# A change to a kernel

A Trainium2 kernel in Tile for eight cores. Each change is traced through the code before it is run; then its result is given, and at the end why.

## The inputs

From the reference program:

~~~python
kernel_name = 'mk_vit_tower_d1_tok_img4096_r4_60071d'
~~~

The reference program's inputs, by name, type and shape, before any split over the cores:

~~~text
x: bfloat16 [16, 128, 64, 2]
L0_tok_log_dt: bfloat16 [128]
L0_tok_B: bfloat16 [128, 64, 2]
L0_tok_inv_A_real: bfloat16 [128, 64]
L0_tok_A_imag: bfloat16 [128, 64]
L0_attn_wq: bfloat16 [4096, 1024]
L0_attn_wk: bfloat16 [1024, 1024]
L0_attn_wv: bfloat16 [1024, 1024]
L0_attn_wo: bfloat16 [1024, 4096]
L0_ffn_W: bfloat16 [1024, 1024]
L0_ffn_bias: bfloat16 [1024]
L0_ffn_A: bfloat16 [16, 16, 1024]
L0_ffn_Bf: bfloat16 [16, 1024, 16]
L0_ffn_coeffs: bfloat16 [16]
L0_ffn_scales: bfloat16 [16]
~~~

## The kernel

This version passes the check below.

~~~python
import math
from contextlib import ExitStack
import numpy as np
from concourse import mybir
from concourse.libnrt import CoreAddress
from concourse.replica_groups import get_dma_mask_from_physical, logical_to_physical_core_id
F32 = mybir.dt.float32
BF = mybir.dt.bfloat16
I32 = mybir.dt.int32
I16 = mybir.dt.int16
ACT = mybir.ActivationFunctionType
ALU = mybir.AluOpType
AX = mybir.AxisListType
ET = mybir.EngineType
R8 = ("core_a", "core_b", "hbm")
GROUPS = [list(range(8))]
MAGIC = 12582912.0
TURN = 4294967296.0
NK = 18
def input_shard_spec():
    return {
        "x": (None, R8, None, None),
        "L0_tok_log_dt": (R8,),
        "L0_tok_B": (R8, None, None),
        "L0_tok_inv_A_real": (R8, None),
        "L0_tok_A_imag": (R8, None),
        "L0_attn_wq": (R8, None),
        "L0_attn_wk": (R8, None),
        "L0_attn_wv": (R8, None),
        "L0_attn_wo": (R8, None),
        "L0_ffn_W": (R8, None),
        "L0_ffn_Bf": (None, R8, None),
    }
def _to_rank0(arm):
    rank = arm.logical % 8
    phys = [logical_to_physical_core_id(arm.logical - rank + r, arm.node_id_4) for r in range(8)]
    masks = [get_dma_mask_from_physical(p, phys[0]) for p in phys]
    return rank, CoreAddress.from_physical(phys[0]), masks
def _consts():
    p = np.arange(128)
    im = p >= 64
    inv = 1.0 / 10000.0 ** (np.arange(0, 128, 2, dtype=np.float64) / 128)
    ang = np.arange(128)[None, :] * inv[p % 64][:, None]
    f = np.zeros((128, 256), np.float32)
    f[:, 0:128] = np.cos(ang).T
    f[:, 128:256] = (np.sin(ang) * np.where(p < 64, -1.0, 1.0)[:, None]).T
    m = np.where(np.arange(128)[None, :] <= p[:, None], 0.0, -1e30).astype(np.float32)
    def q(t):
        return np.int64(t * TURN).astype(np.uint32).view(np.int32)
    k = np.concatenate([128 * np.arange(8), 128 * np.arange(8), [1, 1]])
    c = np.zeros((128, 76), np.int32)
    c[:, 0:7] = np.arange(7)
    c[:, 7:25] = k
    c[:, 25:33] = q(0.25)
    c[:64, 41] = q(0.25)
    c[64:, 42] = q(0.75)
    c[:, 43] = np.where(im, q(0.5), q(0.25)) + (2 << 16)
    g = c.view(np.float32)
    g[:, 44:62] = np.concatenate([128.0 * np.arange(8), [4, 8, 16, 32, 64, 96], np.arange(4)])
    g[:, 70] = np.where(im, 0.0, -1.0)
    g[:, 71] = np.where(im, 1.0, 0.0)
    g[:, 72] = 1e-5
    g[:, 73] = 1.0
    g[:, 74] = -0.5
    return f, c, m
def kernel(tc, ins, outs):
    nc = tc.nc
    ctx = ExitStack()
    V, S, G, T = nc.vector, nc.scalar, nc.gpsimd, nc.tensor
    out = outs[0]
    cf_np, ci_np, cm_np = _consts()
    cf_d = nc.inline_tensor(cf_np, name="cst_f")
    ci_d = nc.inline_tensor(ci_np, name="cst_i")
    with tc.sbuf_pool(name="const", bufs=1) as cp, tc.sbuf_pool(
        name="work", bufs=2
    ) as wp, tc.sbuf_pool(name="nat", bufs=7) as np_, tc.psum_pool(name="mm", bufs=4) as pmm, tc.psum_pool(
        name="sc", bufs=2
    ) as psc, tc.psum_pool(name="tr", bufs=2) as ptr:
        cf = cp.tile([128, 256], F32, name="cf")
        cb = cp.tile([128, 256], BF, name="cb")
        ci = cp.tile([128, 76], I32, name="ci")
        cif = ci[:].bitcast(F32)
        ident = cb[:, 0:128]
        ones = cb[:, 128:256]
        eps = cif[:, 72:73]
        cmask = cp.tile([128, 128], F32, name="cmask")
        wv_all = cp.tile([128, 8, 8, 128], BF, name="wv_all")
        wk_all = cp.tile([128, 8, 8, 128], BF, name="wk_all")
        wq_all = [cp.tile([128, 8, 8, 128], BF, name=f"wq_all{j}") for j in range(4)]
        wo_all = [cp.tile([128, 8, 8, 128], BF, name="wo_all0")]
        xT = cp.tile([128, 8, 2, 8, 16], BF, name="xT")
        shared = [wv_all, wk_all, *wq_all, *wo_all, xT]
        bias_b = cp.tile([128, 1024], BF, name="bias_b")
        early = tc.sbuf_pool(name="early", bufs=1)
        ep = early.__enter__()
        ctx.enter_context(tc.manual_schedule(engines={ET.PE, ET.Activation, ET.DVE, ET.Pool, ET.SP}))
        ld_b = ep.tile([128, 16], BF, name="ld_b")
        prm_b = ep.tile([16, 4, 2, 64], BF, name="prm_b")
        xn = ep.tile([128, 2, 128], BF, name="xn")
        nat = {}
        def load_nat(name, ap, eng=nc.sync):
            if name not in nat:
                nat[name] = np_.tile([128, 1024], BF, name="nat")
            eng.dma_start(out=nat[name][:], in_=ap)
        for name in ("wv", "wk"):
            nat[name] = np_.tile([128, 1024], BF, name="nat")
        def load_a(i, nm, eng):
            eng.dma_start(out=prm_b[:, i], in_=ins[nm][:, :].unsqueeze(1).to_broadcast([16, 2, 64]))
        nc.sync.dma_start(out=ld_b[:], in_=ins["L0_tok_log_dt"][:].partition_broadcast(128))
        V.memset(ident, 0.0)
        G.affine_select(
            out=ident, in_=ident, compare_op=ALU.not_equal, fill=1.0, base=0, pattern=[[-1, 128]], channel_multiplier=1
        )
        V.memset(ones, 1.0 / 1024)
        load_a(1, "L0_tok_A_imag", nc.sync)
        load_a(0, "L0_tok_inv_A_real", nc.sync)
        nc.sync.dma_start(out=ci[:], in_=ci_d[:, :])
        load_nat("wk", ins["L0_attn_wk"][:, :])
        nc.sync.dma_start(
            out=prm_b[:, 2:4].rearrange("h a b n -> h (a b n)").rearrange("h (a f) -> h a f", a=2),
            in_=ins["L0_tok_B"][:, :, :].rearrange("h n r -> h (n r)").unsqueeze(1).to_broadcast([16, 2, 128]),
        )
        xrow = ins["x"][:, :, :, :].rearrange("c h n r -> (c h) (n r)").rearrange("(t p) f -> p t f", p=128)
        for t in range(2):
            nc.sync.dma_start(out=xn[:, t], in_=xrow[:, t])
        load_nat("wv", ins["L0_attn_wv"][:, :])
        for j in range(4):
            load_nat(f"wq{j}", ins["L0_attn_wq"][j * 128 : (j + 1) * 128, :])
        for j in range(4):
            load_nat(f"wo{j}", ins["L0_attn_wo"][:, j * 1024 : (j + 1) * 1024])
        snds = {}
        wkp = []
        msum = ep.tile([128, 128], BF, name="msum")
        def centre_sum(name):
            dst = snds[name] = np_.tile([128, 1024], BF, name="snd")
            nm = snds[name + "m"] = wp.tile([128, 1], F32, name="nmean")
            S.activation(dst[:], nat[name][:], ACT.Copy, scale=-1.0 / 1024, accum_out=nm[:])
        def centre(name, eng=V):
            w = nat[name]
            eng.tensor_scalar(w[:], w[:], snds[name + "m"][:], None, op0=ALU.add)
        def flip(name, pool=ptr):
            p = snds[name + "p"] = pool.tile([128, 1024], BF, name={ptr: "tr", pmm: "mm", psc: "sc"}[pool])
            for a in range(8):
                T.transpose(p[:, a * 128 : (a + 1) * 128], nat[name][:, a * 128 : (a + 1) * 128], ident)
        def sum_wk():
            p = snds["wks"] = ptr.tile([128, 128], F32, name="tr")
            for a in range(8):
                T.matmul(
                    p[:], lhsT=nat["wk"][:, a * 128 : (a + 1) * 128], rhs=ident, start=a == 0, stop=a == 7
                )
        def flip_wk():
            for q in range(2):
                p = pmm.tile([128, 512], F32, name="mm")
                for i in range(4):
                    a = q * 4 + i
                    o = p[:, i * 128 : (i + 1) * 128]
                    T.matmul(o, lhsT=nat["wk"][:, a * 128 : (a + 1) * 128], rhs=ident, start=True, stop=False)
                    T.matmul(o, lhsT=ones, rhs=msum[:], start=False, stop=True)
                wkp.append(p)
        def evict_wk(q):
            S.activation(snds["wk"][:, q * 512 : (q + 1) * 512], wkp[q][:], ACT.Copy)
        def send_part(name, dst, k, a0, a1):
            d = dst[:, :, a0:a1]
            inc = cc1.remote_dma_broadcast_einops(
                d.rearrange("p r a o -> p r (a o)"), snds[name][:, a0 * 128 : a1 * 128], remote_sem=cc1.sems[k],
                repeat="R p f -> S p R f",
            )
            cc1.wait_inc(cc1.sems[k], inc, acquire=[d])
        def evict(name, eng):
            if name in ("wo1", "wo2", "wo3"):
                snds[name] = nat[name]
            elif name not in snds:
                snds[name] = np_.tile([128, 1024], BF, name="snd")
            p = snds.pop(name + "p")
            if eng is V:
                V.tensor_copy(snds[name][:], p[:])
            else:
                S.activation(snds[name][:], p[:], ACT.Copy)
        def ag(cc, k, dst, src):
            inc = cc.remote_dma_broadcast_einops(
                dst[:].rearrange("p r a o -> p r (a o)"), src[:], remote_sem=cc.sems[k], repeat="R p f -> S p R f"
            )
            cc.wait_inc(cc.sems[k], inc, acquire=[dst[:]])
        cm1 = tc.collective(replica_groups=GROUPS, shared_outs=[t[:] for t in shared], sems=11)
        cc1 = cm1.__enter__()
        sem_of = {"wq0": 3, "wq1": 4, "wq2": 5, "wq3": 6, "wo0": 7}
        dst_of = {"wo0": wo_all[0]}
        dst_of.update({f"wq{j}": wq_all[j] for j in range(4)})
        def send1(name):
            ag(cc1, sem_of[name], dst_of[name], snds.pop(name))
        sm = ep.tile([128, 24, 16], F32, name="sm")
        def s_(i, n=1):
            return sm[:, i] if n == 1 else sm[:, i : i + n]
        dt = s_(0)
        S.activation(dt, ld_b[:], ACT.Exp)
        pt = psc.tile([128, 512], F32, name="sc")
        pb = pmm.tile([128, 512], F32, name="mm")
        def spread(o, lhsT):
            T.matmul(o, lhsT=lhsT, rhs=ident[0:16, 0:16], start=True, stop=True)
        pa_ = ptr.tile([128, 512], F32, name="tr")
        for k, p in ((1, pa_), (0, pt)):
            spread(p[:, 0:16], prm_b[:, k].rearrange("h a n -> h (a n)"))
        bri = prm_b[:, 2:4].rearrange("h a b n -> h (a b n)").rearrange("h (m r) -> h m r", r=2)
        for i, r in enumerate((0, 1, 0)):
            spread(pb[:, i * 16 : (i + 1) * 16], bri[:, :, r])
        ar, prm, t0, t1 = s_(1), s_(2, 4), s_(6), s_(7)
        ai = s_(2)
        Fi = ep.tile([128, 16], I32, name="Fi")
        S.activation(ar, pt[:, 0:16], ACT.Exp)
        V.scalar_tensor_tensor(t0, in0=pa_[:, 0:16], scalar=TURN / (2 * math.pi), in1=dt, op0=ALU.mult, op1=ALU.mult)
        V.tensor_scalar(t1, t0, MAGIC * TURN, MAGIC * TURN, op0=ALU.add, op1=ALU.subtract)
        V.tensor_tensor(Fi[:], t0, t1, op=ALU.subtract)
        S.activation(ai, pa_[:, 0:16], ACT.Copy)
        dar = s_(8)
        V.scalar_tensor_tensor(dar, in0=ar, scalar=-1.0, in1=dt, op0=ALU.mult, op1=ALU.mult)
        sum_wk()
        xri = ep.tile([128, 2, 16, 16, 2], BF, name="xri")
        px = psc.tile([128, 512], F32, name="sc")
        for u in range(2):
            for t in range(2):
                for r in range(2):
                    T.matmul(
                        px[u * 64 : (u + 1) * 64, (r * 2 + t) * 128 : (r * 2 + t + 1) * 128],
                        lhsT=xn[:, t].rearrange("p (m r) -> p m r", r=2)[:, :, r],
                        rhs=ident,
                        start=True,
                        stop=True,
                    )
        FK = ep.tile([128, 7, 16], I32, name="FK")
        pa = ep.tile([128, NK, 16], I32, name="pa")
        qg = ep.tile([128, 18, 16], F32, name="qg")
        qa, ge = qg[:, 0:8], qg[:, 8:14]
        mf = ep.tile([128, 16, 32], F32, name="mf", tag="dm")
        G.tensor_tensor(
            qg[:], dar.unsqueeze(1).to_broadcast([128, 18, 16]),
            cif[:, 44:62].unsqueeze(2).to_broadcast([128, 18, 16]), op=ALU.mult,
        )
        S.activation(mf[:, :, 0:4].rearrange("p h k -> p k h"), qg[:, 14:18], ACT.Exp)
        S.activation(qg[:, 0:14], qg[:, 0:14], ACT.Exp)
        G.tensor_tensor(
            pa[:, 8:16], Fi[:].unsqueeze(1).to_broadcast([128, 8, 16]),
            ci[:, 7:15].unsqueeze(2).to_broadcast([128, 8, 16]), op=ALU.mult,
        )
        G.tensor_tensor(
            pa[:, 16:18], Fi[:].unsqueeze(1).to_broadcast([128, 2, 16]),
            ci[:, 41:43].unsqueeze(2).to_broadcast([128, 2, 16]), op=ALU.add,
        )
        G.tensor_tensor(
            pa[:, 0:8], pa[:, 8:16], ci[:, 25:26].unsqueeze(2).to_broadcast([128, 8, 16]), op=ALU.add
        )
        sq, hs_, ri, pab = s_(9, 2), s_(11), s_(12), s_(13, 2)
        al, be, al2 = s_(15), s_(16), s_(17)
        pcd = s_(18, 2)
        side = [
            lambda: V.tensor_tensor(sq, s_(1, 2), s_(1, 2), op=ALU.mult),
            lambda: V.tensor_tensor(hs_, s_(9), s_(10), op=ALU.add),
            lambda: V.reciprocal(ri, hs_),
            lambda: V.scalar_tensor_tensor(
                sq, in0=s_(1, 2), scalar=2.0, in1=ri.unsqueeze(1).to_broadcast([128, 2, 16]), op0=ALU.mult, op1=ALU.mult
            ),
            lambda: V.tensor_tensor(pab, sq, pb[:, 0:32].rearrange("p (a h) -> p a h", a=2), op=ALU.mult),
            lambda: V.tensor_tensor(pcd, sq, pb[:, 16:48].rearrange("p (a h) -> p a h", a=2), op=ALU.mult),
            lambda: V.tensor_tensor(al, s_(14), s_(13), op=ALU.subtract),
            lambda: V.tensor_tensor(be, s_(18), s_(19), op=ALU.add),
            lambda: V.tensor_copy(al2, al),
        ]
        SIDE = [side[0:1], side[1:2], side[2:3], side[3:4], side[4:5], side[5:7], []]
        FH = ep.tile([128, 7, 16], I16, name="FH")
        ph = ep.tile([128, 128, 8], I32, name="ph")
        ph16 = ph[:].bitcast(I16)
        F32H = FH[:].bitcast(I32)
        V.tensor_copy(FH[:, 0], Fi[:].bitcast(I16).rearrange("p (h t) -> p h t", t=2)[:, :, 1])
        V.tensor_copy(ph16[:, 0], ci[:].bitcast(I16)[:, 87:88].to_broadcast([128, 16]))
        V.tensor_tensor(
            FK[:], Fi[:].unsqueeze(1).to_broadcast([128, 7, 16]),
            ci[:, 0:7].unsqueeze(2).to_broadcast([128, 7, 16]), op=ALU.logical_shift_left,
        )
        for e in range(7):
            k = 1 << e
            V.tensor_tensor(
                ph[:, k : 2 * k], ph[:, 0:k], F32H[:, e].unsqueeze(1).to_broadcast([128, k, 8]), op=ALU.add,
            )
            if e == 0:
                V.tensor_copy(FH[:, 1:7], FK[:, 1:7].bitcast(I16).rearrange("p e (h t) -> p e h t", t=2)[:, :, :, 1])
            for f in SIDE[e]:
                f()
        mb = ep.tile([128, 16, 128], BF, name="mb")
        def grow(e):
            k = 4 << e
            G.tensor_tensor(
                mf[:, :, k : 2 * k], mf[:, :, 0:k], ge[:, e].unsqueeze(2).to_broadcast([128, 16, k]), op=ALU.mult,
            )
        def grow3(hs):
            n = hs.stop - hs.start
            G.tensor_tensor(
                mb[:, hs, 32:128].rearrange("p h (j k) -> p h j k", j=3),
                mf[:, hs].unsqueeze(2).to_broadcast([128, n, 3, 32]),
                ge[:, 3:6, hs].rearrange("p j h -> p h j").unsqueeze(3).to_broadcast([128, n, 3, 32]),
                op=ALU.mult,
            )
        SC = 2 * math.pi / TURN * (1 - 2.0**-22)
        zs = ep.tile([128, NK, 16], F32, name="zs")
        vb = ep.tile([128, 16, 128], BF, name="vb")
        S.activation(zs[:], pa[:], ACT.Sin, scale=SC)
        snds["wk"] = np_.tile([128, 1024], BF, name="snd")
        S.activation(msum[:], snds["wks"][:], ACT.Copy, scale=-1.0)
        def sine(hs):
            S.activation(
                vb[:, hs].rearrange("p h b -> p b h"), ph16[:, :, hs], ACT.Sin, scale=SC * 65536
            )
        sine(slice(0, 8))
        for r in range(2):
            S.activation(
                xri[:, r].rearrange("p h c t -> p c h t"),
                px[:, r * 256 : (r + 1) * 256]
                .rearrange("p (c h) -> p c h", c=16)
                .unsqueeze(3)
                .to_broadcast([128, 16, 16, 2]),
                ACT.Copy,
            )
        zb = ep.tile([128, 2, 8, 16], BF, name="zb")
        for e in range(3):
            grow(e)
            if e == 1:
                G.tensor_tensor(zb[:, 1], zs[:, 8:16], qa, op=ALU.mult)
        X = zs[:, 16:18]
        V.tensor_tensor(X, X, mf[:, :, 1].unsqueeze(1).to_broadcast([128, 2, 16]), op=ALU.mult)
        for f in side[7:]:
            f()
        V.tensor_tensor(zb[:, 0], zs[:, 0:8], qa, op=ALU.mult)
        V.tensor_tensor(X, X, cif[:, 70:72].unsqueeze(2).to_broadcast([128, 2, 16]), op=ALU.add)
        sb = ep.tile([128, 3, 16], BF, name="sb")
        xa, xb = s_(9, 2), s_(11, 2)
        V.tensor_tensor(xb, X, s_(16, 2), op=ALU.mult)
        V.tensor_tensor(xa, X, s_(15, 2), op=ALU.mult)
        V.tensor_tensor(sb[:, 1], s_(11), s_(12), op=ALU.subtract)
        V.tensor_tensor(
            sb[:, 0:3:2], s_(9).unsqueeze(1).to_broadcast([128, 2, 16]), s_(10).unsqueeze(1).to_broadcast([128, 2, 16]),
            op=ALU.add,
        )
        flip("wv", pmm)
        flip_wk()
        flip("wq0", pmm)
        flip("wq1")
        flip("wq2")
        evict_wk(0)
        grow3(slice(0, 8))
        send_part("wk", wk_all, 0, 0, 2)
        grow3(slice(8, 16))
        S.activation(mb[:, :, 0:32], mf[:], ACT.Copy)
        sine(slice(8, 16))
        evict_wk(1)
        wa = ep.tile([128, 4, 8, 16], BF, name="wa")
        for k in range(2):
            V.tensor_tensor(
                wa[:, 2 * k : 2 * k + 2], sb[:, k : k + 2].unsqueeze(2).to_broadcast([128, 2, 8, 16]), zb[:], op=ALU.mult
            )
        Wb = ep.tile([128, 2, 16, 8], BF, name="Wb")
        V.tensor_tensor(Wb[:, 0].rearrange("p h a -> p a h"), wa[:, 0], wa[:, 1], op=ALU.add)
        V.tensor_tensor(Wb[:, 1].rearrange("p h a -> p a h"), wa[:, 2], wa[:, 3], op=ALU.subtract)
        P = ep.tile([128, 2, 16, 16, 8], BF, name="P")
        def product(hs, rs=(0, 1)):
            n = hs.stop - hs.start
            for r in rs:
                V.tensor_tensor(
                    P[:, r, hs].rearrange("p h c a -> p (h c a)"),
                    xri[:, r, hs].rearrange("p h c t -> p (h c) t").unsqueeze(2).to_broadcast([128, n * 16, 4, 2]),
                    Wb[:, r, hs].unsqueeze(2).to_broadcast([128, n, 16, 8]),
                    op=ALU.mult,
                )
        def decay(hs, eng):
            eng.tensor_tensor(vb[:, hs], vb[:, hs], mb[:, hs], op=ALU.mult)
        xs = ep.tile([128, 16, 8, 16], BF, name="xs", tag="dm")
        def kernel_mm(h0, n, pool=pmm):
            pk = pool.tile([128, 512], F32, name="mm" if pool is pmm else "sc")
            for i in range(n):
                h = h0 + i
                for r in range(2):
                    T.matmul(
                        pk[:, i * 128 : (i + 1) * 128],
                        lhsT=vb[:, h, :],
                        rhs=P[:, r, h].rearrange("p c a -> p (c a)"),
                        start=r == 0,
                        stop=r == 1,
                    )
            return pk
        def kernel_out(h0, n, pk, eng):
            o = xs[:, :, :, h0 : h0 + n]
            i_ = pk[:, 0 : n * 128].rearrange("p (h c a) -> p c a h", h=n, a=8)
            if eng is V:
                V.tensor_copy(o, i_)
            else:
                S.activation(o, i_, ACT.Copy)
        decay(slice(11, 14), G)
        product(slice(0, 8))
        decay(slice(0, 8), V)
        product(slice(8, 12))
        decay(slice(8, 11), V)
        product(slice(12, 16))
        decay(slice(14, 16), V)
        flip("wq3", pmm)
        sets = ((0, 4, psc, S), (4, 4, psc, S), (8, 3, pmm, S), (11, 3, psc, V), (14, 2, psc, S))
        pk = [kernel_mm(h0, n, pool) for h0, n, pool, _ in sets]
        for (h0, n, _, e), p in zip(sets, pk):
            kernel_out(h0, n, p, e)
        inc = cc1.remote_dma_broadcast_einops(
            xT[:].rearrange("p r c a h -> p r (c a h)"),
            xs[:].rearrange("p (s c) a h -> p s (c a h)", s=8),
            remote_sem=cc1.sems[1],
            rearrange="R p s f -> s p R f",
        )
        cc1.wait_inc(cc1.sems[1], inc, acquire=[xT[:]])
        send_part("wk", wk_all, 9, 2, 4)
        send_part("wk", wk_all, 8, 4, 8)
        V.memset(cf[:, 0:1], 0.0)
        nc.sync.dma_start(out=cf[:], in_=cf_d[:, :])
        flip("wo0", psc)
        flip("wo1", psc)
        flip("wo2", pmm)
        flip("wo3")
        for nm in ("wq0", "wq1", "wq2", "wq3"):
            evict(nm, V)
        for nm in ("wv", "wo2", "wo0", "wo3"):
            evict(nm, S)
        send_part("wv", wv_all, 2, 0, 4)
        send_part("wv", wv_all, 10, 4, 8)
        send1("wq0")
        early.__exit__(None, None, None)
        late = tc.sbuf_pool(name="late", bufs=1)
        lp = late.__enter__()
        lw = ctx.enter_context(tc.sbuf_pool(name="latew", bufs=2))
        l3 = ctx.enter_context(tc.sbuf_pool(name="late3", bufs=3))
        A_n = lp.tile([128, 2, 1024], BF, name="A_n")
        nc.sync.dma_start(out=A_n[:], in_=ins["L0_ffn_A"][:, :, :].rearrange("(t e) r d -> (e r) t d", t=2))
        load_nat("ww", ins["L0_ffn_W"][:, :])
        nc.sync.dma_start(out=cmask[:], in_=nc.inline_tensor(cm_np, name="cst_m")[:, :])
        nc.sync.dma_start(out=bias_b[:], in_=ins["L0_ffn_bias"][:].partition_broadcast(128))
        Bf_n = lp.tile([128, 16, 16], BF, name="Bf_n")
        nc.sync.dma_start(out=Bf_n[:], in_=ins["L0_ffn_Bf"][:, :, :].rearrange("e o r -> o e r"))
        wer = lp.tile([128, 4], BF, name="wer")
        for t in range(2):
            for i, nm in enumerate(("L0_ffn_coeffs", "L0_ffn_scales")):
                nc.sync.dma_start(
                    out=wer[:, 2 * i + t : 2 * i + t + 1],
                    in_=ins[nm][8 * t : 8 * t + 8].unsqueeze(1).to_broadcast([8, 16]).unsqueeze(2),
                )
        xc = cp.tile([128, 8, 2, 8, 16], BF, name="xc")
        xcf = xc[:].rearrange("p a c r h -> p a (c r h)")
        xsq = lp.tile([128, 2, 8, 128], BF, name="xsq")
        xsum = lp.tile([128, 2, 256], BF, name="xsum")
        Vt = cp.tile([128, 2, 1024], BF, name="Vt")
        x4 = Vt[:, 0, :].rearrange("p (a t) -> p a t", a=4)
        for c in range(2):
            v = [xT[:, :, c, 4 * k : 4 * k + 4, :].rearrange("p r a h -> p a r h") for k in range(2)]
            V.tensor_tensor(
                x4[:, :, c * 128 : (c + 1) * 128].rearrange("p a (r h) -> p a r h", r=8), v[0], v[1], op=ALU.add
            )
        V.tensor_tensor(x4[:, 0:2], x4[:, 0:2], x4[:, 2:4], op=ALU.add)
        V.tensor_tensor(xsum[:, 0], x4[:, 0], x4[:, 1], op=ALU.add)
        evict("wo1", V)
        cosr = cp.tile([128, 2, 128], F32, name="cosr")
        sinr = cp.tile([128, 2, 128], BF, name="sinr")
        cos2 = cosr[:].rearrange("p c s -> p (c s)").unsqueeze(1).to_broadcast([128, 2, 256])
        sin2 = sinr[:].rearrange("p c s -> p (c s)").unsqueeze(1).to_broadcast([128, 2, 256])
        def two(ap):
            return ap.rearrange("p (k t) -> p k t", k=2)
        def project(w, g0):
            p = pmm.tile([128, 512], F32, name="mm")
            for i in range(2):
                for a in range(8):
                    T.matmul(
                        p[:, i * 256 : (i + 1) * 256],
                        lhsT=w[:, g0 + i, a, :],
                        rhs=xcf[:, a, :],
                        start=a == 0,
                        stop=a == 7,
                    )
            return p
        def rope(dst, p):
            rope2(dst, p, rope1(p))
        def rope1(p):
            qs = lw.tile([128, 512], BF, name="qs")
            S.activation(qs[0:64, :], p[64:128, :], ACT.Copy)
            S.activation(qs[64:128, :], p[0:64, :], ACT.Copy)
            return qs
        def rope2(dst, p, qs):
            m1 = lw.tile([128, 512], BF, name="m1")
            V.tensor_tensor(two(m1[:]), two(p[:]), cos2, op=ALU.mult)
            V.tensor_tensor(two(qs[:]), two(qs[:]), sin2, op=ALU.mult)
            G.tensor_tensor(dst, qs[:], m1[:], op=ALU.add)
        Kt = cp.tile([128, 8, 256], BF, name="Kt")
        def kdst(g):
            return Kt[:, g : g + 2, :].rearrange("p g t -> p (g t)")
        PARTS = ((0, 2), (2, 4), (4, 8))
        def keys(i, q, mid=lambda: None):
            if q == 0:
                pk.append(pmm.tile([128, 512], F32, name="mm"))
            for k in range(2):
                for a in range(*PARTS[q]):
                    T.matmul(
                        pk[i][:, k * 256 : (k + 1) * 256],
                        lhsT=wk_all[:, 2 * i + k, a, :],
                        rhs=xT[:, :, :, a, :].rearrange("p r c h -> p c r h"),
                        start=a + k == 0,
                        stop=a == 7 and k == 1,
                    )
                if k == 0:
                    mid()
        pk = []
        keys(0, 0)
        keys(1, 0)
        keys(2, 0)
        keys(3, 0)
        pst = psc.tile([128, 512], F32, name="sc")
        T.matmul(pst[:, 0:256], lhsT=ones, rhs=xsum[:, 0], start=True, stop=True)
        meanb = lp.tile([128, 2, 128], BF, name="meanb")
        S.activation(meanb[:].rearrange("p c t -> p (c t)"), pst[:, 0:256], ACT.Copy)
        for c in range(2):
            V.tensor_tensor(
                xc[:, :, c],
                xT[:, :, c].rearrange("p r a h -> p a r h"),
                meanb[:, c].unsqueeze(1).to_broadcast([128, 8, 128]),
                op=ALU.subtract,
            )
        xcc = [xcf[:, :, c * 128 : (c + 1) * 128] for c in range(2)]
        S.activation(xsq[:, 0], xcc[0], ACT.Square)
        V.tensor_tensor(xsq[:, 1], xcc[1], xcc[1], op=ALU.mult)
        V.tensor_tensor(xsq[:, :, 0:4], xsq[:, :, 0:4], xsq[:, :, 4:8], op=ALU.add)
        V.tensor_tensor(xsq[:, :, 0:2], xsq[:, :, 0:2], xsq[:, :, 2:4], op=ALU.add)
        V.tensor_tensor(xsum[:, 1].rearrange("p (c t) -> p c t", c=2), xsq[:, :, 0], xsq[:, :, 1], op=ALU.add)
        for i in range(4):
            keys(i, 1)
        keys(0, 2)
        keys(1, 2)
        pvar = psc.tile([128, 512], F32, name="sc")
        def variance():
            for c in range(2):
                T.matmul(
                    pvar[:, c : c + 1], lhsT=xsum[:, 1, c * 128 : (c + 1) * 128], rhs=ones[:, 0:1], start=True,
                    stop=True,
                )
        keys(2, 2, variance)
        rT = cp.tile([128, 2], F32, name="rT")
        V.tensor_scalar(rT[:], pvar[:, 0:2], 1e-5, None, op0=ALU.add)
        G.tensor_tensor(rT[:], rT[:], cif[:, 74:75].to_broadcast([128, 2]), op=ALU.pow)
        diag = lp.tile([128, 2, 128], F32, name="diag")
        for c in range(2):
            V.tensor_scalar(diag[:, c], ident, rT[:, c : c + 1], None, op0=ALU.mult)
        ptab = psc.tile([128, 512], F32, name="sc")
        def tables():
            for i in range(2):
                for c in range(2):
                    T.matmul(
                        ptab[:, (2 * i + c) * 128 : (2 * i + c + 1) * 128], lhsT=cf[:, i * 128 : (i + 1) * 128],
                        rhs=diag[:, c], start=True, stop=True,
                    )
        keys(3, 2)
        tables()
        qk = [rope1(pk[0])]
        S.activation(wp.tile([128, 1], F32, name="warm")[:], eps, ACT.Exp)
        V.tensor_copy(cosr[:].rearrange("p c s -> p (c s)"), ptab[:, 0:256])
        S.activation(sinr[:].rearrange("p c s -> p (c s)"), ptab[:, 256:512], ACT.Copy)
        qk.append(rope1(pk[1]))
        rope2(kdst(0), pk[0], qk[0])
        rope2(kdst(2), pk[1], qk[1])
        send1("wq1")
        for i in (2, 3):
            rope(kdst(2 * i), pk[i])
        send1("wq2")
        send1("wq3")
        def lora_centre(t):
            nm = wp.tile([128, 1], F32, name="nmean")
            S.activation(xsq[:, 0].rearrange("p a t -> p (a t)"), A_n[:, t], ACT.Copy, scale=-1.0 / 1024, accum_out=nm[:])
            V.tensor_scalar(A_n[:, t], A_n[:, t], nm[:], None, op0=ALU.add)
        pv_ = {}
        for half in range(2):
            for c in range(2):
                for q in range(2):
                    if half == 0:
                        pv_[c, q] = psc.tile([128, 512], F32, name="sc") if c else ptr.tile([128, 512], F32, name="tr")
                    p = pv_[c, q]
                    for a in range(half * 4, half * 4 + 4):
                        T.matmul(
                            p[:],
                            lhsT=xcf[:, a, c * 128 : (c + 1) * 128],
                            rhs=wv_all[:, q * 4 : q * 4 + 4, a, :],
                            start=a == 0,
                            stop=a == 7,
                        )
                    if half:
                        o = Vt[:, c, q * 512 : (q + 1) * 512]
                        if q:
                            V.tensor_scalar(o, p[:], rT[:, c : c + 1], None, op0=ALU.mult)
                        else:
                            S.activation(o, p[:], ACT.Copy, scale=rT[:, c : c + 1])
                        if c + q == 1:
                            lora_centre(c)
        centre_sum("ww")
        centre("ww")
        attnT = lp.tile([128, 8, 4, 256], BF, name="attnT")
        scl = 1.0 / math.sqrt(128.0)
        units = [(j, g) for j in range(4) for g in (0, 2, 4, 6)]
        N = len(units)
        pq, Qs, PR, SU, PT, PO = {}, {}, {}, {}, {}, {}
        def proj(u):
            j, g = units[u]
            pq[u] = project(wq_all[j], g)
        def rope_a(u):
            pq[u] = pq[u], rope1(pq[u])
        def rope_b(u):
            Qs[u] = l3.tile([128, 512], BF, name="Q")
            rope2(Qs[u][:], *pq.pop(u))
        def ropeq(u):
            Qs[u] = l3.tile([128, 512], BF, name="Q")
            rope(Qs[u][:], pq.pop(u))
        def blk(i, c):
            return slice(i * 256 + c * 128, i * 256 + c * 128 + 128)
        IC = [(i, c) for i in range(2) for c in range(2)]
        def scores(u):
            j, g = units[u]
            ps = psc.tile([128, 512], F32, name="sc")
            Q = Qs.pop(u)
            for i, c in IC:
                T.matmul(
                    ps[:, blk(i, c)],
                    lhsT=Q[:, blk(i, c)],
                    rhs=Kt[:, g + i, c * 128 : (c + 1) * 128],
                    start=True,
                    stop=True,
                )
            return ps
        def softmax(u, ps):
            s = lw.tile([128, 512], F32, name="s")
            mx = l3.tile([128, 4], F32, name="mx")
            pr = l3.tile([128, 512], BF, name="pr")
            su = l3.tile([128, 4], F32, name="su")
            for n, (i, c) in enumerate(IC):
                V.tensor_tensor_reduce(
                    out=s[:, blk(i, c)],
                    in0=ps[:, blk(i, c)],
                    in1=cmask[:],
                    scale=-scl,
                    scalar=3.0e38,
                    op0=ALU.add,
                    op1=ALU.min,
                    accum_out=mx[:, n : n + 1],
                )
            for n, (i, c) in enumerate(IC):
                S.activation(
                    pr[:, blk(i, c)], s[:, blk(i, c)], ACT.Exp, scale=-1.0, bias=mx[:, n : n + 1],
                    accum_out=su[:, n : n + 1],
                )
            PR[u], SU[u] = pr, su
        def normalise(u):
            su = SU.pop(u)
            V.reciprocal(su[:], su[:])
            b = PR[u][:].rearrange("p (n k) -> p n k", n=4)
            G.tensor_tensor(b, b, su[:].unsqueeze(2).to_broadcast([128, 4, 128]), op=ALU.mult)
        def transpose(u):
            pT = ptr.tile([128, 1024], BF, name="tr")
            pr = PR.pop(u)
            for i, c in IC:
                T.transpose(pT[:, blk(i, c)], pr[:, blk(i, c)], ident)
            PT[u] = lw.tile([128, 512], BF, name="prT")
            V.tensor_copy(PT[u][:], pT[:, 0:512])
        def pv(u):
            j, g = units[u]
            po = psc.tile([128, 512], F32, name="sc")
            pT = PT.pop(u)
            for i, c in IC:
                T.matmul(
                    po[:, blk(i, c)],
                    lhsT=Vt[:, c, (g + i) * 128 : (g + i + 1) * 128],
                    rhs=pT[:, blk(i, c)],
                    start=True,
                    stop=True,
                )
            PO[u] = po
        def out_copy(u):
            j, g = units[u]
            if u % 2:
                V.tensor_copy(attnT[:, g : g + 2, j, :], two(PO.pop(u)[:]))
            else:
                S.activation(attnT[:, g : g + 2, j, :], two(PO.pop(u)[:]), ACT.Copy)
        cc3 = {}
        def open2():
            for j in (1, 2, 3):
                tag = ("wv_all", "wk_all", "wq_all0")[j - 1]
                wo_all.append(cp.tile([128, 8, 8, 128], BF, name=f"wo_all{j}", tag=tag))
            cc3["ww"] = cp.tile([128, 8, 8, 128], BF, name="ww_all", tag="wq_all1")
            cc3["cm"] = tc.collective(
                replica_groups=GROUPS, shared_outs=[*(t[:] for t in wo_all[1:]), cc3["ww"][:]], sems=4
            )
            cc3["cc"] = cc3["cm"].__enter__()
        def wo_piece(j):
            ag(cc3["cc"], j - 1, wo_all[j], snds.pop(f"wo{j}"))
        BwT = lp.tile([128, 2, 128], BF, name="BwT")
        wern = lp.tile([128, 2], F32, name="wern")
        def lora():
            V.tensor_tensor(wern[:], wer[:, 0:2], wer[:, 2:4], op=ALU.mult)
            p = ptr.tile([128, 1024], BF, name="tr")
            for t in range(2):
                T.transpose(
                    p[:, t * 128 : (t + 1) * 128], Bf_n[:, 8 * t : 8 * t + 8, :].rearrange("o e r -> o (e r)"), ident
                )
            for t in range(2):
                V.tensor_scalar(
                    BwT[:, t, :], p[:, t * 128 : (t + 1) * 128], wern[:, t : t + 1], None, op0=ALU.mult
                )
        def ww_piece(q):
            s_ww = snds["ww"]
            p = ptr.tile([128, 512], F32, name="tr")
            for i in range(4):
                a = q * 4 + i
                o = p[:, i * 128 : (i + 1) * 128]
                T.matmul(o, lhsT=nat["ww"][:, a * 128 : (a + 1) * 128], rhs=ident, start=True, stop=False)
                for t in range(2):
                    T.matmul(o, lhsT=A_n[:, t, a * 128 : (a + 1) * 128], rhs=BwT[:, t, :], start=False, stop=t == 1)
            V.tensor_copy(s_ww[:, q * 512 : (q + 1) * 512], p[:])
            if q:
                ag(cc3["cc"], 3, cc3["ww"], s_ww)
                cc3["cm"].__exit__(None, None, None)
        pw = {}
        CH = [(jj, g) for jj in range(4) for g in range(8)]
        def wo_cols(q):
            return (q * 4, 4) if q < 2 else (q * 2, 2)
        def wo_mm(c, q, n):
            b, k = wo_cols(q)
            if n == 0:
                pw[c, q] = pmm.tile([128, 512], F32, name="mm")
            jj, g = CH[n]
            for i in range(k):
                T.matmul(
                    pw[c, q][:, i * 128 : (i + 1) * 128],
                    lhsT=wo_all[g // 2][:, b + i, (g % 2) * 4 + jj, :],
                    rhs=attnT[:, g, jj, c * 128 : (c + 1) * 128],
                    start=n + i == 0,
                    stop=n == 31 and i == k - 1,
                )
        early_wo = [(0, q, n) for q in range(2) for n in range(24)]
        def fill(k):
            for _ in range(min(k, len(early_wo))):
                wo_mm(*early_wo.pop(0))
        proj(0)
        proj(1)
        ropeq(0)
        send1("wo0")
        cm1.__exit__(None, None, None)
        proj(2)
        ropeq(1)
        for u in range(N + 3):
            if u < N:
                ps = scores(u)
            if 0 <= u - 3 < N and u % 2:
                out_copy(u - 3)
            if 0 <= u - 1 < N:
                normalise(u - 1)
            if u + 2 < N:
                rope_a(u + 2)
            if u < N:
                softmax(u, ps)
            if 0 <= u - 2 < N:
                transpose(u - 2)
            if 0 <= u - 3 < N and u % 2 == 0:
                out_copy(u - 3)
            if u + 2 < N:
                rope_b(u + 2)
            if u + 3 < N:
                proj(u + 3)
            else:
                fill(8 if u < N else 12)
            if u == 6:
                open2()
                wo_piece(1)
            elif u == 7:
                wo_piece(2)
            elif u == 9:
                wo_piece(3)
            elif u == 8:
                lora()
            elif u in (10, 11):
                ww_piece(u - 10)
            if 0 <= u - 2 < N:
                pv(u - 2)
        ww_all = cc3["ww"]
        fill(99)
        for q in range(2):
            for n in range(24, 32):
                wo_mm(0, q, n)
        oss = [np_.tile([128, 1024], BF, name="nat")]
        x2a = lp.tile([128, 2, 1024], BF, name="x2a", tag="A_n")
        og = [cp.tile([128, 8, 1024], BF, name=f"og{c}", tag=f"wq_all{c + 2}") for c in range(2)]
        st, rs, h2b = {}, {}, {}
        G.memset(og[1][:], 0.0)
        G.memset(og[0][:, :, 768:1024], 0.0)
        def raw(c, q):
            b, k = wo_cols(q)
            V.tensor_tensor(
                x2a[:, c, b * 128 : (b + k) * 128].rearrange("p (a r h) -> p a r h", a=k, r=8),
                pw[c, q][:, 0 : k * 128].rearrange("p (a r h) -> p a r h", a=k, r=8),
                xT[:, :, c, b : b + k, :].rearrange("p r a h -> p a r h"),
                op=ALU.add,
            )
        def back(c, q):
            b, k = wo_cols(q)
            if q == 0:
                st[c] = wp.tile([128, 2 + c, 6], F32, name=f"st{c}")
                h2b[c] = cp.tile([128, 1024], F32, name=f"h2b{c}", tag=("Kt", "Vt")[c])
            p = ptr.tile([128, 1024], BF, name="tr")
            for i in range(k):
                T.transpose(p[:, i * 128 : (i + 1) * 128], x2a[:, c, (b + i) * 128 : (b + i + 1) * 128], ident)
            V.bn_stats(st[c][:, q - (q > 1), :], p[:, 0 : k * 128])
            return p
        def bias(c, q, p):
            b, k = wo_cols(q)
            b = slice(b * 128, (b + k) * 128)
            V.tensor_tensor(h2b[c][:, b], p[:, 0 : k * 128], bias_b[:, b], op=ALU.add)
        def norm2(c):
            mv = wp.tile([128, 2], F32, name="mv")
            V.bn_aggr(mv[:], st[c][:])
            rs[c] = wp.tile([128, 1], F32, name="rs")
            V.tensor_scalar(rs[c][:], mv[:, 1:2], 1e-5, None, op0=ALU.add)
            G.tensor_tensor(rs[c][:], rs[c][:], cif[:, 74:75], op=ALU.pow)
        def ffn_mm(c, q, n, p, chunks):
            x2T = x2a[:, c].rearrange("p (a t) -> p a t", a=8)
            for a in chunks:
                T.matmul(
                    p[:, 0:n], lhsT=x2T[:, a, :], rhs=ww_all[:, q * n // 128 : (q + 1) * n // 128, a, :],
                    start=a == 0, stop=a == 7,
                )
        def result(c, q, n, p):
            cols = slice(q * n, q * n + n)
            os_ = oss[0][:, cols] if n == 512 or (c, q) == (0, 2) else og[c][:, 0, cols]
            V.scalar_tensor_tensor(
                os_, in0=p[:, 0:n], scalar=rs[c][:], in1=h2b[c][:, cols], op0=ALU.mult, op1=ALU.add
            )
            return os_
        def ffn(c, q, n, pool=psc):
            p = pool.tile([128, 512], F32, name="sc" if pool is psc else "mm")
            ffn_mm(c, q, n, p, range(8))
            return result(c, q, n, p)
        LAST = [(0, 3), (1, 0), (1, 1), (1, 2), (1, 3)]
        with tc.collective(replica_groups=GROUPS, shared_outs=[o[:] for o in og], sems=2 + 2 * len(LAST)) as cc2:
            dst = out[:, :, :].rearrange("(r c) t d -> c t r d", c=2)
            def send(k, c, qs, os_):
                inc = cc2.remote_dma_broadcast_einops(
                    og[c][:, :, qs], os_, remote_sem=cc2.sems[k], repeat="R p f -> S p R f"
                )
                cc2.wait_inc(cc2.sems[k], inc, acquire=[og[c][:, :, qs]])
                nc.sync.dma_start(out=dst[c][:, :, qs], in_=og[c][:, :, qs])
            def cols(q, n=1):
                return slice(q * 256, (q + n) * 256)
            def near_far(masks):
                wide = [r for r in range(1, 8) if masks[r].bit_count() == 16]
                return wide, [r for r in range(1, 8) if r not in wide]
            def send_p2p(which):
                for arm in tc.SwitchCoreId([ET.Pool], n=256):
                    rank, to, masks = _to_rank0(arm)
                    groups = near_far(masks)
                    for i in which:
                        c, q = LAST[i]
                        for k, ranks in enumerate(groups):
                            sem = cc2.sems[2 + 2 * i + k]
                            if rank in ranks:
                                cc2.remote_dma(
                                    og[c][:, rank, cols(q)], og[c][:, 0, cols(q)], remote_sem=sem, pid=to.pnc,
                                    routing_id=to.rid, dma_engine_mask=masks[rank],
                                )
                            elif rank == 0 and ranks:
                                cc2.wait_inc(
                                    sem, sum(masks[r].bit_count() for r in ranks),
                                    acquire=[og[c][:, r, cols(q)] for r in ranks],
                                )
            def store_rows(c, ranks, cs):
                while ranks:
                    n = 1
                    while n < len(ranks) and ranks[n] == ranks[0] + n:
                        n += 1
                    rows = slice(ranks[0], ranks[0] + n)
                    nc.sync.dma_start(out=dst[c][:, rows, cs], in_=og[c][:, rows, cs])
                    ranks = ranks[n:]
            def store_last():
                for arm in tc.SwitchCoreId([ET.SP], n=256):
                    rank, _, masks = _to_rank0(arm)
                    if rank == 0:
                        near, far = near_far(masks)
                        own = [0]
                        for ranks, i in (
                            (own, 0), (near, 0), (own, 1), (far, 0), (near, 1), (own, 2), (near, 2), (far, 1),
                            (own, 3), (near, 3), (far, 2), (own, 4), (near, 4), (far, 3), (far, 4),
                        ):
                            c, q = LAST[i]
                            store_rows(c, ranks, cols(q))
            for q in range(2):
                raw(0, q)
            early_wo.extend((1, 0, n) for n in range(32))
            fill(3)
            b0 = [back(0, 0)]
            fill(4)
            b0.append(back(0, 1))
            norm2(0)
            for q in range(2):
                bias(0, q, b0[q])
            fill(32)
            raw(1, 0)
            early_wo.extend((1, 2, n) for n in range(32))
            send(0, 0, slice(0, 512), ffn(0, 0, 512))
            send(1, 0, cols(2), ffn(0, 2, 256))
            bias(1, 0, back(1, 0))
            fill(32)
            raw(1, 2)
            early_wo.extend((1, 3, n) for n in range(32))
            fill(8)
            bias(1, 2, back(1, 2))
            fill(24)
            raw(1, 3)
            p03 = psc.tile([128, 512], F32, name="sc")
            ffn_mm(0, 3, 256, p03, range(5))
            b3 = back(1, 3)
            ffn_mm(0, 3, 256, p03, range(5, 8))
            result(0, 3, 256, p03)
            send_p2p((0,))
            norm2(1)
            bias(1, 3, b3)
            for q in range(4):
                ffn(1, q, 256, pmm if q > 1 else psc)
            send_p2p((1, 2, 3, 4))
            store_last()
        ctx.close()
        late.__exit__(None, None, None)
~~~

## The check

Each version is built for the chip and then run in the instruction-level simulator with its race detector on. The run must end, and the outputs must be finite and agree with the reference within bounds. A version can fail by a data race, a semaphore race, a deadlock, NaN or inf, wrong values, a read of memory that it has not written, or a refusal by the build. The simulator fills memory that was never written with NaN and refuses most reads of bytes that still belong to an earlier tile. Tile gives a tile its slot at its first write; tiles of one tag take their slots in the order in which the code first writes them, while other ready work may be reordered; a deadlock over slots is found when the kernel is built.

## Change 1, to the kernel above

~~~diff
--- before.py
+++ after.py
@@ -56,7 +56,7 @@
     c[64:, 42] = q(0.75)
     c[:, 43] = np.where(im, q(0.5), q(0.25)) + (2 << 16)
     g = c.view(np.float32)
-    g[:, 44:62] = np.concatenate([128.0 * np.arange(8), [4, 8, 16, 32, 64, 96], np.arange(4)])
+    g[:, 44:54] = np.concatenate([128.0 * np.arange(8), [4, 8]])
     g[:, 70] = np.where(im, 0.0, -1.0)
     g[:, 71] = np.where(im, 1.0, 0.0)
     g[:, 72] = 1e-5
@@ -228,15 +228,18 @@
                     )
         FK = ep.tile([128, 7, 16], I32, name="FK")
         pa = ep.tile([128, NK, 16], I32, name="pa")
-        qg = ep.tile([128, 18, 16], F32, name="qg")
+        qg = ep.tile([128, 14, 16], F32, name="qg")
         qa, ge = qg[:, 0:8], qg[:, 8:14]
         mf = ep.tile([128, 16, 32], F32, name="mf", tag="dm")
         G.tensor_tensor(
-            qg[:], dar.unsqueeze(1).to_broadcast([128, 18, 16]),
-            cif[:, 44:62].unsqueeze(2).to_broadcast([128, 18, 16]), op=ALU.mult,
+            qg[:, 0:10], dar.unsqueeze(1).to_broadcast([128, 10, 16]),
+            cif[:, 44:54].unsqueeze(2).to_broadcast([128, 10, 16]), op=ALU.mult,
         )
-        S.activation(mf[:, :, 0:4].rearrange("p h k -> p k h"), qg[:, 14:18], ACT.Exp)
-        S.activation(qg[:, 0:14], qg[:, 0:14], ACT.Exp)
+        for k in range(4):
+            S.activation(mf[:, :, k], dar, ACT.Exp, scale=float(k))
+        for i, k in enumerate((16, 32, 64, 96)):
+            S.activation(ge[:, 2 + i], dar, ACT.Exp, scale=float(k))
+        S.activation(qg[:, 0:10], qg[:, 0:10], ACT.Exp)
         G.tensor_tensor(
             pa[:, 8:16], Fi[:].unsqueeze(1).to_broadcast([128, 8, 16]),
             ci[:, 7:15].unsqueeze(2).to_broadcast([128, 8, 16]), op=ALU.mult,
@@ -275,11 +278,14 @@
             FK[:], Fi[:].unsqueeze(1).to_broadcast([128, 7, 16]),
             ci[:, 0:7].unsqueeze(2).to_broadcast([128, 7, 16]), op=ALU.logical_shift_left,
         )
-        for e in range(7):
+        def double(e, ws):
             k = 1 << e
             V.tensor_tensor(
-                ph[:, k : 2 * k], ph[:, 0:k], F32H[:, e].unsqueeze(1).to_broadcast([128, k, 8]), op=ALU.add,
-            )
+                ph[:, k : 2 * k, ws], ph[:, 0:k, ws],
+                F32H[:, e, ws].unsqueeze(1).to_broadcast([128, k, ws.stop - ws.start]), op=ALU.add,
+            )
+        for e in range(7):
+            double(e, slice(0, 4 if e == 6 else 8))
             if e == 0:
                 V.tensor_copy(FH[:, 1:7], FK[:, 1:7].bitcast(I16).rearrange("p e (h t) -> p e h t", t=2)[:, :, :, 1])
             for f in SIDE[e]:
@@ -322,14 +328,15 @@
         for e in range(3):
             grow(e)
             if e == 1:
-                G.tensor_tensor(zb[:, 1], zs[:, 8:16], qa, op=ALU.mult)
+                z2 = zs[:, 0:16].rearrange("p (z a) h -> p z a h", z=2)
+                G.tensor_tensor(zb[:], z2, qa.unsqueeze(1).to_broadcast([128, 2, 8, 16]), op=ALU.mult)
         X = zs[:, 16:18]
         V.tensor_tensor(X, X, mf[:, :, 1].unsqueeze(1).to_broadcast([128, 2, 16]), op=ALU.mult)
         for f in side[7:]:
             f()
-        V.tensor_tensor(zb[:, 0], zs[:, 0:8], qa, op=ALU.mult)
         V.tensor_tensor(X, X, cif[:, 70:72].unsqueeze(2).to_broadcast([128, 2, 16]), op=ALU.add)
         sb = ep.tile([128, 3, 16], BF, name="sb")
+        double(6, slice(4, 8))
         xa, xb = s_(9, 2), s_(11, 2)
         V.tensor_tensor(xb, X, s_(16, 2), op=ALU.mult)
         V.tensor_tensor(xa, X, s_(15, 2), op=ALU.mult)
@@ -430,20 +437,6 @@
         lp = late.__enter__()
         lw = ctx.enter_context(tc.sbuf_pool(name="latew", bufs=2))
         l3 = ctx.enter_context(tc.sbuf_pool(name="late3", bufs=3))
-        A_n = lp.tile([128, 2, 1024], BF, name="A_n")
-        nc.sync.dma_start(out=A_n[:], in_=ins["L0_ffn_A"][:, :, :].rearrange("(t e) r d -> (e r) t d", t=2))
-        load_nat("ww", ins["L0_ffn_W"][:, :])
-        nc.sync.dma_start(out=cmask[:], in_=nc.inline_tensor(cm_np, name="cst_m")[:, :])
-        nc.sync.dma_start(out=bias_b[:], in_=ins["L0_ffn_bias"][:].partition_broadcast(128))
-        Bf_n = lp.tile([128, 16, 16], BF, name="Bf_n")
-        nc.sync.dma_start(out=Bf_n[:], in_=ins["L0_ffn_Bf"][:, :, :].rearrange("e o r -> o e r"))
-        wer = lp.tile([128, 4], BF, name="wer")
-        for t in range(2):
-            for i, nm in enumerate(("L0_ffn_coeffs", "L0_ffn_scales")):
-                nc.sync.dma_start(
-                    out=wer[:, 2 * i + t : 2 * i + t + 1],
-                    in_=ins[nm][8 * t : 8 * t + 8].unsqueeze(1).to_broadcast([8, 16]).unsqueeze(2),
-                )
         xc = cp.tile([128, 8, 2, 8, 16], BF, name="xc")
         xcf = xc[:].rearrange("p a c r h -> p a (c r h)")
         xsq = lp.tile([128, 2, 8, 128], BF, name="xsq")
@@ -458,6 +451,24 @@
         V.tensor_tensor(x4[:, 0:2], x4[:, 0:2], x4[:, 2:4], op=ALU.add)
         V.tensor_tensor(xsum[:, 0], x4[:, 0], x4[:, 1], op=ALU.add)
         evict("wo1", V)
+        V.memset(cmask[:, 0:1], 0.0)
+        nc.sync.dma_start(out=cmask[:], in_=nc.inline_tensor(cm_np, name="cst_m")[:, :])
+        load_nat("ww", ins["L0_ffn_W"][:, :])
+        A_n = lp.tile([128, 2, 1024], BF, name="A_n")
+        for t in range(2):
+            nc.sync.dma_start(
+                out=A_n[:, t], in_=ins["L0_ffn_A"][8 * t : 8 * t + 8, :, :].rearrange("e r d -> (e r) d")
+            )
+        nc.sync.dma_start(out=bias_b[:], in_=ins["L0_ffn_bias"][:].partition_broadcast(128))
+        Bf_n = lp.tile([128, 16, 16], BF, name="Bf_n")
+        nc.sync.dma_start(out=Bf_n[:], in_=ins["L0_ffn_Bf"][:, :, :].rearrange("e o r -> o e r"))
+        wer = lp.tile([128, 4], BF, name="wer")
+        for t in range(2):
+            for i, nm in enumerate(("L0_ffn_coeffs", "L0_ffn_scales")):
+                nc.sync.dma_start(
+                    out=wer[:, 2 * i + t : 2 * i + t + 1],
+                    in_=ins[nm][8 * t : 8 * t + 8].unsqueeze(1).to_broadcast([8, 16]).unsqueeze(2),
+                )
         cosr = cp.tile([128, 2, 128], F32, name="cosr")
         sinr = cp.tile([128, 2, 128], BF, name="sinr")
         cos2 = cosr[:].rearrange("p c s -> p (c s)").unsqueeze(1).to_broadcast([128, 2, 256])
@@ -593,8 +604,6 @@
                             V.tensor_scalar(o, p[:], rT[:, c : c + 1], None, op0=ALU.mult)
                         else:
                             S.activation(o, p[:], ACT.Copy, scale=rT[:, c : c + 1])
-                        if c + q == 1:
-                            lora_centre(c)
         centre_sum("ww")
         centre("ww")
         attnT = lp.tile([128, 8, 4, 256], BF, name="attnT")
@@ -744,10 +753,12 @@
         proj(0)
         proj(1)
         ropeq(0)
+        lora_centre(0)
         send1("wo0")
         cm1.__exit__(None, None, None)
         proj(2)
         ropeq(1)
+        lora_centre(1)
         for u in range(N + 3):
             if u < N:
                 ps = scores(u)
~~~

### Trace

1. Hunks in order.
 - Constants: `g[:, 44:54]` replaces `g[:, 44:62]`.
 - `qg` shrinks from 18 to 14 rows. The Pool product covers rows 0:10, and eight ScalarE Exps write `mf[:, :, 0..3]` and `ge[:, 2..5]` from `dar`.
 - `double(e, ws)` replaces the doubling body. Trip 6 covers words 0:4 of `ph` first and words 4:8 later.
 - One Pool product writes all of `zb`; the VectorE product for `zb[:, 0]` goes.
 - The block of late loads moves below `evict("wo1", V)`, with a new memset of `cmask[:, 0:1]` and `A_n` split into two DMAs.
 - `lora_centre(0)` and `lora_centre(1)` move behind `ropeq(0)` and `ropeq(1)`. Tag `nmean` and buffer `xsq` are touched.

2. Constants. Columns 44..51 hold 0, 128, ..., 896 and columns 52, 53 hold 4, 8. Columns 54..61 become zero. Is any of them still read? The only reader of that range is `cif[:, 44:54]`; the others use 70:72, 72:73 and 74:75. The integer fields at 0:7, 7:15, 25, 41:43 and word 43 (half-word 87) are untouched.

3. Rows of `qg`. `ge = qg[:, 8:14]`. Rows 0:8 get `128*k*dar`, row 8 gets `4*dar` and row 9 gets `8*dar`. The loop writes `ge[:, 2 + i]`, which is rows 10, 11, 12, 13, with Exp of 16, 32, 64, 96 times `dar`. The final `S.activation(qg[:, 0:10], qg[:, 0:10], ACT.Exp)` leaves rows 10:14 alone, so none is exponentiated twice, and it reads only rows that the Pool product wrote.
 Consumers: `grow(0)` has k=4 and factor row 8; `grow(1)` has k=8 and row 9; `grow(2)` has k=16 and `ge[:, 2]`, which is exp(16·dar). `grow3` takes `ge[:, 3:6]` with 32, 64, 96. All match the old exponents.

4. `mf[:, :, k]` for k=0..3 is [128,16] at step 32, and `dar` is [128,16]. Could scale 0.0 give a bad value? The Trainium skill's ScalarE page gives `func(scale * in + bias)`; `dar` is a finite product of two exponentials, so k=0 gives exp(0)=1, the value the old 0 multiplier gave. `grow(0)` reads `mf[:, :, 0:4]`, four columns all written by ScalarE; the ordering to Pool comes from access tracking. Column 1 is what `X` multiplies by, still exp(dar).

5. The doubling. `ph` is [128,128,8] int32, each word holding two heads; `F32H` is [128,7,8].
 Trip 0: k=1, ws=0:8, writes row 1 from row 0 and `F32H[:, 0]`, which comes from the copy into `FH[:, 0]`. The copy into `FH[:, 1:7]` follows under `e == 0`, before trip 1 reads `F32H[:, 1]`.
 Trip 3: k=8, rows 8:16 from 0:8, all words.
 Trip 6: k=64, rows 64:128, words 0:4 only, which is heads 0..7.
 `sine(slice(0, 8))` reads `ph16[:, :, 0:8]`, exactly words 0:4, so all 128 rows are ready. Is the second half ready for `sine(slice(8, 16))`? `double(6, slice(4, 8))` stands just after `sb` is created, and the second sine comes after `grow3(slice(8, 16))`, later in the program, so it is a tracked read after write. Shapes are [128,64,4] on all three operands.

6. Does that late `double` race with the first sine, still running on ScalarE? The sine reads words 0:4 of every row; the write lands in words 4:8 of rows 64:128. The bytes are disjoint. If the tracker works on a covering range it adds a wait of VectorE on ScalarE. Could that wait form a cycle? ScalarE's first sine reads only `ph` words 0:4, which are behind earlier VectorE work, and its write is the first one to `vb`, so the edge points backwards in program order. The read-side rows 0:64 and the written rows do not overlap.

7. `zb`. `zs[:, 0:16]` as `p z a h` is [128,2,8,16]; `qa` unsqueezed is the same shape. z=0 multiplies zs rows 0:8 and z=1 rows 8:16, as the two old products did. Both operands and the output lie in SBUF, so the rule that GpSimd cannot touch PSUM is met. `zs` is wholly written by the Sin of `pa`, whose rows 0:18 have three Pool writers. Meanwhile VectorE updates `X = zs[:, 16:18]` in place, other rows. The reader is `wa`, with `zb[:]` on VectorE, a tracked wait on Pool; Pool's product waits only for ScalarE's Sin and Exp, both issued earlier. No stale half remains.

8. VectorE's neighbours of the removed product: `side[7:]` writes `be` and `al2`, then `X` plus the constant, then `double`, then `xb` and `xa`. None of them touches `zb`. Nothing lost an ordering it needed.

9. Moved loads. `V.memset(cmask[:, 0:1], 0.0)` covers fp32 column 0 and the DMA rewrites the whole tile afterwards, a tracked write after write; softmax's first read of `cmask` is in the unit loop. The memset makes SP wait for VectorE's place after `evict("wo1", V)`. Does VectorE wait on anything SP issues later? Its preceding work needs `xT`, whose sends are already issued, and the `tr` and `nat` tiles of `wo1`, loaded long before. No cycle.

10. The `nat` tag has 7 slots. First writes run wk, wv, wq0..wq3, wo0, then wo1, wo2, wo3 on the slots of the first releases, then ww on the next. ww is the eleventh tile and needs the fourth release, wq1; its reads end with `flip("wq1")`, well before. `evict("wo1", V)` writes an already placed tile, so moving ww behind it changes no slot order.

11. `A_n[:, t]` from `L0_ffn_A[8t : 8t+8]` as `(e r) d`: the old pattern `(t e) r d -> (e r) t d` with t=2 placed expert 8t+e, row r at partition 16e+r, slot t. The same. `A_n` now has its first write after `xsum` in pool `late`, which changes placement only; its tag mate `x2a` is first written in `raw`, after `ww_piece`. The bytes taken over from `early`, including `xs` as a send source, are guarded by tracked releases; none of those release conditions needs a later instruction of VectorE or SP.

12. `lora_centre`. The removed condition `c + q == 1` in the second half fired at (0,1) with c=0 and at (1,0) with c=1, so two calls, t=0 and t=1. Two remain. `nmean` has two slots: ww's `nm` first, then t=0, then t=1 on ww's slot, whose last reader `centre("ww")` is earlier on VectorE. The scratch output `xsq[:, 0]` has no later reader, and its earlier readers precede. The consumer of `A_n` is `ww_piece` at u=10 and 11, after both calls, so the centring is complete. The early readers `keys`, `project` and scores do not use `A_n`.

13. Also moved: `bias_b`, `Bf_n`, `wer`. First readers are `lora()` at u=8 and `bias` after the loop; each follows its load in the program.

14. Weighing: every place closed. The riskiest new access is the second half of the last doubling beside the running first sine; `double(6, slice(4, 8))` writes words that `ph16[:, :, 0:8]` never covers, and it precedes `sine(slice(8, 16))`. Remaining doubt lies in slot placement of the late pool, which the printed lines show only in part. The version is expected to pass.

Verdict before the run: it passes the check (chance of passing: 88 in 100).

### Result

The version was refused by the build.

~~~text
AssertionError: integer add on dt.int32: both inputs are broadcast or strided along the free dim; the exact integer add streams one of them contiguously — copy one to a contiguous tile first
~~~

## Trying a fix

The message refuses an int32 add whose two inputs are both broadcast or strided in the free dim. Change 1 gives `double` a word range `ws`. For trips 0 to 5 it is 0:8, so `ph[:, 0:k, ws]` is one run of k*8 words and only `F32H` is broadcast. Trip 6 takes `slice(0, 4)`: `ph[:, 0:64, 0:4]` is 64 runs of 4 words at step 8, beside a broadcast `F32H[:, 6, 0:4]`. The later `double(6, slice(4, 8))` has the same slip. A repair must make one input contiguous in each half. Storing `ph` as [128, 2, 128, 4] does so for both halves without an extra copy or tile and also keeps the output contiguous. It keeps the split and both placements; seed and sine views must follow.

~~~diff
--- before.py
+++ after.py
@@ -270,21 +270,22 @@
         SIDE = [side[0:1], side[1:2], side[2:3], side[3:4], side[4:5], side[5:7], []]
         FH = ep.tile([128, 7, 16], I16, name="FH")
-        ph = ep.tile([128, 128, 8], I32, name="ph")
+        ph = ep.tile([128, 2, 128, 4], I32, name="ph")
         ph16 = ph[:].bitcast(I16)
         F32H = FH[:].bitcast(I32)
         V.tensor_copy(FH[:, 0], Fi[:].bitcast(I16).rearrange("p (h t) -> p h t", t=2)[:, :, 1])
-        V.tensor_copy(ph16[:, 0], ci[:].bitcast(I16)[:, 87:88].to_broadcast([128, 16]))
+        V.tensor_copy(ph16[:, :, 0], ci[:].bitcast(I16)[:, 87:88].unsqueeze(2).to_broadcast([128, 2, 8]))
         V.tensor_tensor(
             FK[:], Fi[:].unsqueeze(1).to_broadcast([128, 7, 16]),
             ci[:, 0:7].unsqueeze(2).to_broadcast([128, 7, 16]), op=ALU.logical_shift_left,
         )
-        def double(e, ws):
+        def double(e, w):
             k = 1 << e
             V.tensor_tensor(
-                ph[:, k : 2 * k, ws], ph[:, 0:k, ws],
-                F32H[:, e, ws].unsqueeze(1).to_broadcast([128, k, ws.stop - ws.start]), op=ALU.add,
+                ph[:, w, k : 2 * k], ph[:, w, 0:k],
+                F32H[:, e, 4 * w : 4 * w + 4].unsqueeze(1).to_broadcast([128, k, 4]), op=ALU.add,
             )
         for e in range(7):
-            double(e, slice(0, 4 if e == 6 else 8))
+            for w in range(1 if e == 6 else 2):
+                double(e, w)
             if e == 0:
                 V.tensor_copy(FH[:, 1:7], FK[:, 1:7].bitcast(I16).rearrange("p e (h t) -> p e h t", t=2)[:, :, :, 1])
@@ -313,5 +314,5 @@
         def sine(hs):
             S.activation(
-                vb[:, hs].rearrange("p h b -> p b h"), ph16[:, :, hs], ACT.Sin, scale=SC * 65536
+                vb[:, hs].rearrange("p h b -> p b h"), ph16[:, hs.start // 8], ACT.Sin, scale=SC * 65536
             )
         sine(slice(0, 8))
@@ -337,5 +338,5 @@
         V.tensor_tensor(X, X, cif[:, 70:72].unsqueeze(2).to_broadcast([128, 2, 16]), op=ALU.add)
         sb = ep.tile([128, 3, 16], BF, name="sb")
-        double(6, slice(4, 8))
+        double(6, 1)
         xa, xb = s_(9, 2), s_(11, 2)
         V.tensor_tensor(xb, X, s_(16, 2), op=ALU.mult)
~~~

Every doubling now streams k*4 adjacent words of one half, and only `F32H` is broadcast. The two `sine` calls read halves 0 and 1, shape [128, 128, 8], with the same heads in the same order. `ph` keeps its 1024 words per partition. Six small adds are new. The remaining risk is a second fault behind the build refusal, in the moved loads, the late pool's placement or the merged `zb` product; the printed lines show none. Chance of passing: 87 in 100.

The patched version passed the check.

The run confirms that the build accepts both half-width adds and that the outputs stay right; no chip ran the patched version. The patch cures the fault for the check. It keeps the split and both placements, and gives up the single full-width add in trips 0 to 5. "A repair must make one input contiguous in each half" is too strong: the Pool add into `pa[:, 16:18]` builds with both inputs broadcast, so GpSimd was a possible place, untried here.

## Why change 1 failed

The deciding rule comes from the message, a check of the builder: a VectorE int32 add has to stream one input contiguously along the free dimension. Before the change the full-width `ph[:, 0:k]` met it in all seven trips. The shift into `FK` has two broadcast inputs but is no add, and the int32 adds into `pa` run on GpSimd and are unchanged.

On a chip. The build refuses this version, so no program exists and nothing reaches a chip.

The trace in hindsight. Step 5 went wrong. It wrote "Shapes are [128,64,4] on all three operands" and settled the doubling on matching shapes and on who writes the words first. It never asked how each int32 operand steps through memory. Step 6 looked at the same half-width accesses only for overlap and waits. Step 9 has a slip that does not bear on the refusal: `flip("wo1", psc)` puts the PSUM tile of `wo1` under tag `sc`, not `tr`.

The printed code showed the departure: the old add had one full contiguous input. It did not show the limit or its full scope, since the Pool add into `pa[:, 16:18]` builds with two broadcast views. The limit is known from the message, which names no engine; that it holds for VectorE and not for that Pool add is inferred from which adds build. Step 14 ranked the second half of this doubling riskiest, but for ordering only. The patched version passed with the moved loads, the merged `zb` product and the regrouped Exp rows left as the change had them, so no second fault showed there.

To carry over. When a change slices the inner axis of an operand of a VectorE int32 add, check that one of the two inputs still runs contiguously along the free dimension; equal shapes do not show it.
